# A change to a kernel

A Trainium2 kernel in raw Bass. Each change is traced through the code before it is run; then its result is given, and at the end why.

## The inputs

From the reference program:

~~~python
kernel_name = 'mk_sandwich_d1_jaxref_r4_667b44'
~~~

The reference program's inputs, by name, type and shape:

~~~text
L0_attn_x: float32 [2, 2048, 256]
L0_attn_Wq: float32 [1024, 256]
L0_attn_Wk: float32 [1024, 256]
L0_attn_Wv: float32 [1024, 256]
L0_attn_Wa: float32 [1024, 256]
L0_attn_ba: float32 [1024]
L0_attn_Wb: float32 [16, 256]
L0_attn_bb: float32 [16]
L0_attn_Wg: float32 [16, 256]
L0_attn_bg: float32 [16]
L0_attn_WaR: float32 [1024, 256]
L0_attn_baR: float32 [1024]
L0_attn_Wo: float32 [256, 1024]
L0_attn_ln_w: float32 [256]
L0_attn_ln_b: float32 [256]
L0_ffn_router_w: float32 [64, 256]
L0_ffn_e_bias: float32 [64]
L0_ffn_Wg: float32 [64, 256, 128]
L0_ffn_Wu: float32 [64, 256, 128]
L0_ffn_Wd: float32 [64, 128, 256]
L0_ffn_SWg: float32 [256, 256]
L0_ffn_SWu: float32 [256, 256]
L0_ffn_SWd: float32 [256, 256]
~~~

## The kernel

This version passes the check below. Parts that the changes do not touch are left out, as marked.

~~~python
# ... lines 1 to 4 stand in the diff
ALU = mybir.AluOpType
ACT = mybir.ActivationFunctionType
F32 = mybir.dt.float32
AX_X = mybir.AxisListType.X
P = 128
C = 64
NB = 6
NW = 2
# ... lines 13 to 16 left out
E = 64
# ... lines 18 to 21 left out
TILES = 320
TABLE = TILES * P + P
BLOCKS = 32
X_RING = 6
Y_RING = 3
ROW = 256 + 1
TAIL = 5600
PACK = 2 * 257 + 256
# ... lines 30 to 36 left out
def order_of_jobs(n, chunks):
    front, route = n + 1 < chunks, n >= 1
# ... lines 39 to 51 left out
class Order:
    def __init__(self, chunks):
        self.chunks = chunks
        self.engine, self.emptied, self.done, self.before = {}, {}, {}, {}
        self.place = {}
        for table, banks in ((SMALL, range(NB)), (WIDE, range(NB, NB + NW))):
            seen, user = collections.Counter(), {}
            signalled, ready = 0, collections.deque(banks)
            for n in range(-1, chunks):
                for kind, i in order_of_jobs(n, chunks):
# ... lines 62 to 70 left out
                    self.before[n, name] = user.get(bank)
                    self.emptied[n, name] = seen[table[kind]]
# ... lines 73 to 84 stand in the diff
    stored = sum(blank_before(m + 1) - blank_before(m) for m in range(n % 3, n + 1, 3))
    eng.wait_ge(t.sem[f"blank{n % 3}_stored"], 16 * stored)
def need(eng, t, name, value):
    if value > 0:
        eng.wait_ge(t.sem[name], value)
def wait_done(eng, t, o, n, name):
    eng.wait_ge(t.sem["front_mm" if o.engine[n, name][0] else "mm_done"], o.done[n, name])
def wait_emptied(eng, t, o, n, name):
    front, engine = o.engine[n, name]
    if engine == "out":
        eng.wait_ge(t.sem["out_emptied"], o.emptied[n, name])
    else:
        eng.wait_ge(t.sem["front_" + engine if front else engine + "_emptied"], o.emptied[n, name])
class Tensors:
    pass
def semaphores(nc, ctx, names):
    sems = {n: ctx.enter_context(nc.semaphore(n)) for n in names}
    return sems, [sems[n] for n in names]
def alloc_shared(nc, ctx):
    t = Tensors()
    def sb(name, shape, dtype=F32):
        return ctx.enter_context(nc.sbuf_tensor(name, shape, dtype))
    t.ident = sb("ident", [P, P])
    t.ps = [ctx.enter_context(nc.psum_tensor(f"bank{i}", [P, 512], F32)) for i in range(8)]
    names = ["consts_loaded", "x_loaded", "x_res_loaded",
             "mm_done", "front_mm", "dve_emptied", "act_emptied", "out_emptied", "front_dve", "front_act",
             "dve_link", "act_link", "ln_var_ready", "ln_guess_ready", "xhat_ready", "x2_made", "y_normed", "res_ready",
             "keys_squared", "norm_ready", "bg_exp_ready", "beta_ready", "key_ready",
             "coef_ready", "act_diag", "pool_diag", "restart_ready", "queries_made",
             "N_ready", "T_ready", "inv_s_ready", "inv_r_ready", "B_ready", "BR_ready", "PR_flipped", "PR_done", "O_flipped", "O_begun", "O_done",
             "scan_done", "log_ready", "dec_ready", "plus_made", "states_ready", "pool_link", "xf_ready",
# ... lines 116 to 123 stand in the diff
    t.sem, t.sems = semaphores(nc, ctx, names)
    return t
def alloc_tail(nc, ctx, t):
    def sb(name, shape, dtype=F32):
        return ctx.enter_context(nc.sbuf_tensor(name, shape, dtype))
# ... lines 129 to 132 left out
    take = carve(t.tail, TAIL)
# ... lines 134 to 137 left out
    t.shg, t.shu, t.shd = (take(512).rearrange("p (k n) -> p k n", n=256) for i in range(3))
    t.sh_sig, t.sh_h, t.sh_y = take(2 * P), take(2 * P), take(256)
    t.upper, t.ones_sq = take(P), take(P)
    t.rw = take(2 * E).rearrange("p (k n) -> p k n", n=E)
    (t.sel, t.sel_sum, t.place, t.score, t.sfc, t.work, t.page_at, t.room, t.page_top, t.total, t.rank, t.fresh,
     t.shift, pages0, pages1) = (take(E) for i in range(15))
    t.pages = [pages0, pages1]
    t.place8 = take(TOP)
    t.e_bias, t.top = take(E), take(E).rearrange("p (g n) -> p g n", n=8)
    t.gsum, t.gtop, t.grep, t.gmask = (take(8) for i in range(4))
    t.wsum = take(2)
# ... lines 149 to 159 stand in the diff
    t.bg_bias = sb("bg_bias", [P, 2, 16])
    t.lnw, t.lnb = sb("lnw", [P, 2]), sb("lnb", [P, 2])
    t.eye = sb("eye", [P, C])
# ... lines 163 to 182 stand in the diff
    t.pq = sb("pq", [P, 2, 16, C])
    t.rqplus = sb("rqplus", [P, 16, C])
    t.V, t.KRt = sb("V", [P, 16, C]), sb("KRt", [P, 16, C])
    t.bgz = sb("bgz", [P, 2, 16])
    t.beta = [sb(f"beta{i}", [P, 2, 16]) for i in range(2)]
    t.L = [sb("L_s", [P, 16, C]), sb("L_r", [P, 16, C])]
    t.T, t.N, t.Z = (sb(n, [P, 32, Q]) for n in ("T", "N", "Z"))
    t.D = t.T
    t.tri, t.step = sb("tri", [P, Q, Q]), sb("step", [P, 256])
    t.inv = [sb("inv_s", [P, 16, C]), sb("inv_r", [P, 16, C])]
    t.pqT = sb("pqT", [P, 16, 2, C])
    t.rqT = sb("rqT", [P, 16, C])
    t.kT = [sb("kT_s", [P, 16, C]), sb("kT_r", [P, 16, C])]
    t.B, t.U = sb("B", [P, 16, C]), sb("U", [P, 16, C])
    t.BR = sb("BR", [P, 16, C])
def alloc_weights(nc, ctx, t):
    t.more = ctx.enter_context(nc.sbuf_tensor("more", [P, 544], F32))
    t.tile_expert = ctx.enter_context(nc.sbuf_tensor("tile_expert", [1, 3 * P], I32))
    t.w = ctx.enter_context(nc.sbuf_tensor("w", [P, E, PACK], F32))
def alloc_experts(t):
    take = carve(t.tail, TAIL)
    t.x_slot = [take(ROW) for i in range(X_RING)]
    t.y_slot = [take(256) for i in range(Y_RING)]
    t.xT_slot, t.h_slot, t.hT_slot, t.sig_slot = ([take(n) for i in range(3)] for n in (2 * P, P, P, P + 1))
    t.term = [take(256) for i in range(4)]
    t.x2_row = take(256)
    take = carve(t.more, 544)
    t.total_row = [take(256) for i in range(2)]
    t.share, t.fin_stats, t.fin_mv, t.fin_tmp = take(8), take(6), take(2), take(2)
# ... lines 212 to 253 left out
    link(nc.vector.match_replace(out=t.grep[:], in_to_replace=t.gtop[:], in_values=t.gsum[:], imm_value=-BIG))
# ... lines 255 to 257 left out
def route_best(nc, t, link):
    link(nc.vector.max(t.gtop[:], t.sfc[:]))
    link(nc.vector.match_replace(out=t.work[:], in_to_replace=t.gtop[:], in_values=t.sfc[:], imm_value=-BIG))
    link(nc.vector.tensor_scalar(t.sel[:], t.work[:], -BIG, None, ALU.is_equal))
    nc.vector.tensor_tensor(t.sel_sum[:], t.sel_sum[:], t.sel[:], ALU.add).then_inc(t.sem["sel_ready"], 1)
def route_weights(nc, t, link, row):
    link(nc.vector.tensor_tensor(t.work[:], t.sel[:], t.score[:], ALU.mult))
# ... lines 265 to 274 stand in the diff
    link(nc.vector.scalar_tensor_tensor(out=t.shift[:], in0=after[:], scalar=float(P), in1=t.page_top[:],
                                        op0=ALU.mult, op1=ALU.subtract))
    nc.vector.tensor_tensor(t.rank[:], t.rank[:], t.page_at[:], ALU.add)
    link(nc.vector.tensor_tensor(t.place[:], t.place[:], t.shift[:], ALU.mult))
    nc.vector.tensor_tensor(t.shift[:], t.shift[:], t.fresh[:], ALU.mult)
    link(nc.vector.tensor_tensor(t.place[:], t.place[:], t.rank[:], ALU.add))
    nc.vector.scalar_tensor_tensor(out=t.room[:], in0=t.fresh[:], scalar=float(P), in1=t.room[:],
                                   op0=ALU.mult, op1=ALU.add)
    link(nc.vector.scalar_tensor_tensor(out=t.place[:], in0=t.place[:], scalar=1.0, in1=t.sel[:],
                                        op0=ALU.add, op1=ALU.mult))
    link(nc.vector.tensor_tensor(t.page_at[:], t.page_at[:], t.shift[:], ALU.add))
    nc.vector.scalar_tensor_tensor(out=t.page_top[:], in0=t.page_at[:], scalar=float(P), in1=t.room[:],
                                   op0=ALU.add, op1=ALU.add)
# ... lines 288 to 297 left out
def wait_scattered(eng, t, count, which=range(TOP)):
    for k in which:
        eng.wait_ge(t.sem[f"scattered{k}"], 16 * count)
# ... lines 301 to 316 left out
        mm = nc.tensor.matmul(ps[:, 0:256], t.sh_h[:, P * half:P * half + P], t.shd[:, half, :],
                              start=(half == 0), stop=(half == 1))
    return mm
def rank_matmuls(nc, t, ps):
    nc.tensor.matmul(ps[:, 0:E], t.upper[:, :], t.sel[:], start=True, stop=True)
    return nc.tensor.matmul(ps[:, E:2 * E], t.ones_sq[:, :], t.sel_sum[:], start=True, stop=True)
# ... lines 323 to 341 left out
        mm = nc.tensor.matmul(ps[:, 256 * m:256 * m + 256], t.ones_pair[:, :],
                              squares[:, 512 * i + 256 * m:512 * i + 256 * m + 256], start=True, stop=True)
    return mm
def key_norms(nc, t, link, sums):
    link(nc.scalar.activation(sums, sums, ACT.Ln, bias=t.tiny[:, 1:2]))
# ... lines 347 to 366 left out
def attention(nc, t, chunks, X, d):
    o = Order(chunks)
    with nc.Block() as block:
# ... lines 370 to 373 left out
        def _(sp):
            def blank_pages(n, begin, end):
                for i in range(begin, end):
                    sp.dma_start(d.table[P * i + 1:P * i + P + 1, :], t.blank[:, :]).then_inc(
                        t.sem[f"blank{n % 3}_stored"], 16)
            for n in range(chunks):
                front, route, ahead = flags(n)
                first = blank_before(n)
                blank_pages(n, first, (3 * first + blank_before(n + 1)) // 4)
                if ahead:
# ... lines 384 to 389 stand in the diff
                    sp.dma_start(t.x_res[C * b:C * b + C, :], X(n, b)).then_inc(t.sem["x_res_loaded"], 16)
                blank_pages(n, (3 * first + blank_before(n + 1)) // 4, (first + blank_before(n + 1)) // 2)
                sp.wait_ge(t.sem["N_ready"], n + 1)
                blank_pages(n, (first + blank_before(n + 1)) // 2, blank_before(n + 1))
                sp.wait_ge(t.sem["sh_ready"], n + 1)
                sp.dma_start(d.sh(n), t.sh_y[:, :]).then_inc(t.sem["sh_stored"], 16)
            sp.wait_ge(t.sem["x_loaded"], 32 * (chunks - 2))
            for n in range(chunks - 3, chunks):
# ... lines 398 to 403 stand in the diff
            def begin(n, name):
                if o.before[n, name]:
                    wait_emptied(pe, t, o, *o.before[n, name])
                return o.bank(t, n, name)
            def four(banks, unit, pairs, first=True, last=True, whole=False, rows=range(8), flip=0):
                for i in rows:
                    for m, (lhsT, rhs) in enumerate(pairs):
                        begin, end = m == 0, m == len(pairs) - 1
                        if whole:
                            begin, end = first and i == rows[0] and begin, last and i == rows[-1] and end
# ... lines 414 to 438 left out
                mm.then_inc(t.sem["front_mm"], 1)
# ... lines 440 to 457 left out
            for n in range(chunks):
                front, route, ahead = flags(n)
# ... lines 460 to 464 left out
                    mm.then_inc(t.sem["front_mm"], 1)
# ... lines 466 to 477 left out
                    gate_matmuls(nc, t, ps).then_inc(t.sem["front_mm"], 1)
# ... lines 479 to 497 left out
                mm.then_inc(t.sem["front_mm"], 1)
# ... lines 499 to 503 left out
                mm.then_inc(t.sem["front_mm"], 1)
# ... lines 505 to 512 left out
                        norm_matmul(nc, t, ps, i).then_inc(t.sem["front_mm"], 1)
                ps = begin(n, "SG")
                shared_up(nc, t, ps).then_inc(t.sem["front_mm"], 1)
# ... lines 516 to 545 left out
                wait_emptied(pe, t, o, n, "X0")
                pe.wait_ge(t.sem["inv_s_ready"], n + 1)
# ... lines 548 to 550 left out
                    ins.then_inc(t.sem["PR_done"], 1)
# ... lines 552 to 554 left out
                ps = begin(n, "SD")
                wait_emptied(pe, t, o, n, "SG")
                shared_down(nc, t, ps).then_inc(t.sem["front_mm"], 1)
                wait_emptied(pe, t, o, n, "X1")
# ... lines 559 to 572 stand in the diff
                for hp in range(8):
                    rows = t.V[:, at_out(hp):at_out(hp) + 2, :].rearrange("p b n -> p (b n)")
                    mm = nc.tensor.matmul(ps[:, 0:256], rows, t.wo[:, hp, :], start=(hp == 0), stop=(hp == 7))
                mm.then_inc(t.sem["mm_done"], 1)
                if front:
# ... lines 578 to 580 left out
        def _(dve):
            links = [0]
            def link(ins):
                links[0] += 1
                ins.then_inc(t.sem["dve_link"], 1)
                dve.wait_ge(t.sem["dve_link"], links[0])
            def mm(n, name):
                wait_done(dve, t, o, n, name)
                return o.bank(t, n, name)
# ... lines 590 to 592 left out
            def masked(n):
                dve.wait_ge(t.sem["coef_ready"], o.base("coef_ready", n + 1))
# ... lines 595 to 597 left out
                                            ALU.mult).then_inc(t.sem["dve_emptied"], 1)
            def running_sum(n, gate):
                dve.wait_ge(t.sem["log_ready"], 2 * n + gate + 1)
                nc.vector.tensor_tensor_scan(t.c[:, gate, :, :].rearrange("p u n -> p (u n)"), t.restart[:],
                                             t.z[:, gate, :], 0.0, ALU.mult, ALU.add).then_inc(t.sem["scan_done"], 1)
            masked(-1)
            for n in range(chunks):
                front, route, ahead = flags(n)
# ... lines 606 to 624 left out
                                            ALU.subtract).then_inc(t.sem["dve_emptied"], 1)
# ... lines 626 to 637 left out
                                            ALU.mult).then_inc(t.sem["dve_emptied"], 1)
# ... lines 639 to 642 left out
                                            ALU.mult).then_inc(t.sem["dve_emptied"], 1)
# ... lines 644 to 660 left out
                    dve.wait_ge(t.sem["PR_done"], 2 * n + h + 1)
                    ps = o.bank(t, n, f"PR{h}")
                    nc.vector.tensor_tensor(r, by_mixed(t.V, h), in_pairs(ps),
                                            ALU.subtract).then_inc(t.sem["dve_emptied"], 1)
# ... lines 665 to 669 left out
                if route:
                    dve.wait_ge(t.sem["sel_ready"], o.base("sel_ready", n + 1))
                    route_weights(nc, t, link, t.xrow[n % 2])
                dve.wait_ge(t.sem["O_begun"], n + 1)
                for h in range(2):
                    ps = mm(n, f"SU{h}")
                    nc.vector.tensor_tensor(by_pair(t.S, h), in_pairs(ps), by_pair(t.S, h),
                                            ALU.add).then_inc(t.sem["dve_emptied"], 1)
                if front:
# ... lines 679 to 681 left out
                    dve.wait_ge(t.sem["dec_ready"], 2 * n + 2)
# ... lines 683 to 685 left out
                    nc.vector.tensor_tensor(t.pq[:, 0, :, 1:C], t.k[:, :, 1:C], t.dec[:, 0, :, 0:C - 1], ALU.mult)
                    nc.vector.tensor_copy(t.pq[:, 0, :, 0:1], t.k[:, :, 0:1])
                for h in range(2):
                    ps = mm(n, f"RU{h}")
                    nc.vector.tensor_tensor(by_pair(t.R, h), in_pairs(ps), by_pair(t.R, h),
                                            ALU.add).then_inc(t.sem["dve_emptied"], 1)
                ps = mm(n, "OUT")
                dve.wait_ge(t.sem["x2_stored"], 16 * n + 16)
                nc.vector.tensor_tensor(t.y[:], ps[:, 0:256], t.res[n % 3][:], ALU.add).then_inc(t.sem["dve_emptied"], 1)
# ... lines 695 to 707 stand in the diff
                    route_record(nc, t, link, n)
                    count_pages(nc, t, n, link)
                wait_emptied(dve, t, o, n, "OUT")
        @block.scalar
        def _(act):
            links = [0]
            def link(ins):
                links[0] += 1
                ins.then_inc(t.sem["act_link"], 1)
                act.wait_ge(t.sem["act_link"], links[0])
            def mm(n, name):
                wait_done(act, t, o, n, name)
                return o.bank(t, n, name)
            def empty(n, name, dst):
                ps = mm(n, name)
                nc.scalar.copy(dst, blk(ps[:, :])).then_inc(t.sem["act_emptied"], 1)
            def front_copy(n, name, dst):
                ps = mm(n, name)
                nc.scalar.copy(dst, blk(ps[:, :])).then_inc(t.sem["front_act"], 1)
# ... lines 727 to 740 left out
            def exp_gate(n, gate):
                for i in range(2):
                    ps = mm(n, f"{'ar'[gate]}{i}")
                    for m in range(4):
                        hp = 4 * i + m
                        ins = nc.scalar.activation(t.z[:, gate, P * hp:P * hp + P], ps[:, P * m:P * m + P], ACT.Exp,
                                                   bias=t.neg_bias[:, gate, hp:hp + 1], scale=-1.0)
                    ins.then_inc(t.sem["front_act"], 1)
# ... lines 749 to 751 left out
            def decays(n, gate):
                act.wait_ge(t.sem["scan_done"], 2 * n + gate + 1)
                link(nc.scalar.activation(t.dec[:, gate, :, :], t.c[:, gate, :, :], ACT.Exp, scale=-1.0))
                nc.scalar.activation(t.c[:, gate, :, :], t.c[:, gate, :, :], ACT.Exp).then_inc(t.sem["dec_ready"], 1)
# ... lines 756 to 775 left out
            for n in range(chunks):
                front, route, ahead = flags(n)
                norms = o.base("ln_var_ready", n)
                need(act, t, "queries_made", o.base("queries_made", n))
                if front:
                    exp_gate(n, 0)
# ... lines 782 to 792 stand in the diff
                    nc.scalar.activation(t.beta[(n + 1) % 2][:], t.bgz[:], ACT.Exp, scale=-1.0).then_inc(t.sem["beta_ready"], 1)
                    log_gate(n, 0)
                if front:
# ... lines 796 to 798 left out
                    need(act, t, "plus_made", o.base("plus_made", n))
                    nc.scalar.activation(t.norms[:], t.k[:].rearrange("p u n -> p (u n)"),
                                         ACT.Square).then_inc(t.sem["keys_squared"], 1)
                ps = mm(n, "RT")
                nc.scalar.copy(t.xfs[:], ps[:, 0:2 * P].rearrange("p (k n) -> p k n", n=P)).then_inc(t.sem["front_act"], 1)
                if ahead:
                    layer_norm(1, norms + 4, t.xhat[:, :], t.res[(n + 2) % 3][:, :]).then_inc(t.sem["xhat_ready"], 1)
# ... lines 806 to 808 left out
                nc.scalar.activation(t.score[:], ps[:, 0:E], ACT.Exp, scale=-1.0).then_inc(t.sem["front_act"], 1)
# ... lines 810 to 812 left out
                if front:
                    front_copy(n, "q0", t.q[:, half[0], :])
                    front_copy(n, "q1", t.q[:, half[1], :])
                    for i in range(2):
                        ps = mm(n, f"NS{i}")
                        nc.scalar.activation(t.norms[:, 512 * i:512 * i + 512], ps[:, :], ACT.Relu,
                                             bias=t.tiny[:, 0:1]).then_inc(t.sem["front_act"], 1)
                    wait_emptied(act, t, o, n, "NS1")
                    key_norms(nc, t, link, t.norms[:])
                if n >= 1:
                    wait_emptied(act, t, o, n - 1, "SG")
                shared_hidden_on_scalar(nc, act, t, link, mm(n, "SG"))
                act.wait_ge(t.sem["N_ready"], n + 1)
# ... lines 826 to 853 stand in the diff
                nc.scalar.copy(t.sh_y[:], ps[:, 0:256]).then_inc(t.sem["front_act"], 1)
                wait_emptied(act, t, o, n, "SD")
                act.sem_inc(t.sem["sh_ready"], 1)
                for h in range(2):
                    empty(n, f"W{h}", t.B[:, half[h], :])
                for h in range(2):
                    act.wait_ge(t.sem["O_done"], 2 * n + h + 1)
                    nc.scalar.copy(t.V[:, half[h], :], blk(o.bank(t, n, f"O{h}")[:, :])).then_inc(t.sem["out_emptied"], 1)
# ... lines 862 to 871 left out
        def _(pool):
# ... lines 873 to 881 left out
            for n in range(chunks):
                front, route, ahead = flags(n)
# ... lines 884 to 916 left out
def first_front(nc, t, X, d, consts, late):
    with nc.Block() as block:
# ... lines 919 to 963 left out
                pool.wait_ge(t.sem["dec_ready"], g + 1)
# ... lines 965 to 974 left out
            def link(ins):
                links[0] += 1
                ins.then_inc(t.sem["dve_link"], 1)
                dve.wait_ge(t.sem["dve_link"], links[0])
# ... lines 979 to 982 left out
                    dve.wait_ge(t.sem["front_mm"], 1)
# ... lines 984 to 997 left out
                    dve.wait_ge(t.sem["front_mm"], 1 + 2 * gate + i + 1)
# ... lines 999 to 1001 left out
                        bc(t.gate_bias[:, gate, 4 * i:4 * i + 4], P), ALU.add).then_inc(t.sem["front_dve"], 1)
# ... lines 1003 to 1007 left out
            dve.wait_ge(t.sem["front_mm"], 10)
# ... lines 1009 to 1014 left out
            dve.wait_ge(t.sem["dec_ready"], 2)
# ... lines 1016 to 1022 left out
            mm.then_inc(t.sem["front_mm"], 1)
# ... lines 1024 to 1031 left out
                    mm.then_inc(t.sem["front_mm"], 1)
# ... lines 1033 to 1038 left out
                mm.then_inc(t.sem["front_mm"], 1)
            pe.wait_ge(t.sem["late_loaded"], 16 * len(late))
            pe.wait_ge(t.sem["front_dve"], 4)
            gate_matmuls(nc, t, t.ps[2]).then_inc(t.sem["front_mm"], 1)
            pe.wait_ge(t.sem["keys_squared"], 1)
            for i in range(2):
                norm_matmul(nc, t, t.ps[i], i).then_inc(t.sem["front_mm"], 1)
        @block.scalar
        def _(act):
            links = [0]
            def link(ins):
                links[0] += 1
                ins.then_inc(t.sem["act_link"], 1)
                act.wait_ge(t.sem["act_link"], links[0])
# ... lines 1053 to 1062 left out
            act.wait_ge(t.sem["front_mm"], 1)
# ... lines 1064 to 1068 left out
            for gate in range(2):
                act.wait_ge(t.sem["front_dve"], 2 * gate + 2)
                link(nc.scalar.activation(t.z[:, gate, :], t.z[:, gate, :], ACT.Exp, scale=-1.0))
                nc.scalar.activation(t.z[:, gate, :], t.z[:, gate, :], ACT.Ln, bias=1.0).then_inc(t.sem["log_ready"], 1)
            for h in range(2):
                act.wait_ge(t.sem["front_mm"], 5 + h + 1)
                ins = nc.scalar.copy(t.k[:, half[h], :], blk(t.ps[4 + h][:, :]))
            ins.then_inc(t.sem["front_act"], 1)
            for h in range(2):
                act.wait_ge(t.sem["front_mm"], 7 + h + 1)
                ins = nc.scalar.copy(t.q[:, half[h], :], blk(t.ps[6 + h][:, :]))
            ins.then_inc(t.sem["front_act"], 1)
            for gate in range(2):
                act.wait_ge(t.sem["scan_done"], gate + 1)
                link(nc.scalar.activation(t.dec[:, gate, :, :], t.c[:, gate, :, :], ACT.Exp, scale=-1.0))
                nc.scalar.activation(t.c[:, gate, :, :], t.c[:, gate, :, :], ACT.Exp).then_inc(t.sem["dec_ready"], 1)
            act.wait_ge(t.sem["front_mm"], 10)
            gate_exp(nc, t, t.ps[2]).then_inc(t.sem["bg_exp_ready"], 1)
            act.wait_ge(t.sem["tiny_ready"], 1)
            sums = t.norms[:]
            for i in range(2):
                act.wait_ge(t.sem["front_mm"], 11 + i)
# ... lines 1091 to 1093 left out
def last_tile(nc, t, d, chunks):
    before, row = t.xrow[(chunks - 1) % 2], t.xrow[chunks % 2]
# ... lines 1096 to 1103 stand in the diff
            def link(ins):
                links[0] += 1
                ins.then_inc(t.sem["dve_link"], 1)
                dve.wait_ge(t.sem["dve_link"], links[0])
# ... lines 1108 to 1114 left out
            nc.vector.tensor_tensor(t.y[:], t.x_res[:], t.y[:], ALU.add).then_inc(t.sem["x2_made"], 1)
# ... lines 1116 to 1120 left out
            route_best(nc, t, link)
            dve.wait_ge(t.sem["sel_ready"], 1)
# ... lines 1123 to 1129 stand in the diff
            link(nc.vector.tensor_copy(t.order_i[:], t.page_order[:]))
            nc.vector.tensor_scalar(t.tab_i[:], t.order_i[:], E - 1, None, ALU.bitwise_and).then_inc(t.sem["tab_ready"], 1)
# ... lines 1132 to 1134 left out
        def _(act):
            links = [0]
            def link(ins):
                links[0] += 1
                ins.then_inc(t.sem["act_link"], 1)
                act.wait_ge(t.sem["act_link"], links[0])
# ... lines 1141 to 1147 left out
            nc.scalar.dma_start(d.x2(chunks), t.y[:, :]).then_inc(t.sem["x2_stored"], 16)
            act.wait_ge(t.sem["front_mm"], 1)
            nc.scalar.copy(t.xfs[:], t.ps[0][:, 0:2 * P].rearrange("p (k n) -> p k n", n=P)).then_inc(
                t.sem["front_act"], 1)
            act.wait_ge(t.sem["front_mm"], 2)
            nc.scalar.activation(t.score[:], t.ps[1][:, 0:E], ACT.Exp, scale=-1.0).then_inc(t.sem["front_act"], 1)
            act.wait_ge(t.sem["front_mm"], 3)
# ... lines 1155 to 1159 left out
            act.wait_ge(t.sem["front_mm"], 5)
# ... lines 1161 to 1168 left out
        def _(pe):
# ... lines 1170 to 1172 left out
            mm.then_inc(t.sem["front_mm"], 1)
# ... lines 1174 to 1176 left out
            mm.then_inc(t.sem["front_mm"], 1)
            shared_up(nc, t, t.ps[3]).then_inc(t.sem["front_mm"], 1)
            pe.wait_ge(t.sem["sel_ready"], 1)
            rank_matmuls(nc, t, t.ps[2]).then_inc(t.sem["front_mm"], 1)
            pe.wait_ge(t.sem["sh_h_ready"], 1)
            shared_down(nc, t, t.ps[5]).then_inc(t.sem["front_mm"], 1)
# ... lines 1183 to 1191 left out
def experts(nc, t, d, out):
    T_bank, gu_bank, hT_bank, y_bank = (0, 1), (2, 3, 4), 5, (6, 7)
    last = TILES + 20
# ... lines 1195 to 1199 left out
    with nc.Block() as block:
        @block.sync
        def _(sp):
# ... lines 1203 to 1209 stand in the diff
                if 0 <= i < TILES:
                    sp.wait_ge(t.sem["y_ready"], i + 1)
                    sp.dma_start(d.y_table[P * i + 1:P * i + P + 1, :], t.y_slot[i % Y_RING]).then_inc(
                        t.sem[f"y_stored{i % Y_RING}"], 16)
                b = block_at(s, 24)
                if b is not None:
                    sp.wait_ge(t.sem["fin_done"], b + 1)
                    for s2 in range(2):
                        sp.dma_start(out[s2, C * b:C * b + C, :], t.total_row[b % 2][C * s2:C * s2 + C, :]).then_inc(
                            t.sem[f"out_stored{b % 2}"], 16)
                b = block_at(s, 10)
                if b is not None:
                    if b >= 2:
                        sp.wait_ge(t.sem[f"out_stored{b % 2}"], 32 * (b // 2))
                    sp.dma_start(t.total_row[b % 2], d.sh(b + 1)).then_inc(t.sem[f"sh_loaded{b % 2}"], 16)
                b = block_at(s, 16)
                if b is not None:
                    need(sp, t, "fin_done", b)
                    sp.dma_start(t.x2_row, d.x2(b + 1)).then_inc(t.sem["x2_loaded"], 16)
            for j in range(2):
                sp.wait_ge(t.sem[f"out_stored{j}"], 32 * (BLOCKS // 2))
        @block.gpsimd
        def _(pool):
            for b in range(BLOCKS):
                for j in range(Y_RING):
                    pool.wait_ge(t.sem[f"y_stored{j}"], 16 * len(range(j, closed(b) + 1, Y_RING)))
                for p in range(TOP // 2):
                    m = TOP // 2 * b + p
                    if m >= 2:
                        pool.wait_ge(t.sem["pair_added"], m - 1)
# ... lines 1240 to 1246 left out
        def _(pe):
            expert = {}
            def transpose(i):
                pe.wait_ge(t.sem[f"row_loaded{i % X_RING}"], 16 * (i // X_RING + 1))
                if i >= 2:
                    pe.wait_ge(t.sem["xT_ready"], i - 1)
# ... lines 1253 to 1255 left out
                mm.then_inc(t.sem["xT_done"], 1)
            def weights(i, begin, n):
                return t.w[:, bass.ds(expert[i], 1), begin:begin + n].rearrange("p o k -> p (o k)")
            def gate_up(i):
                expert[i] = pe.value_load(t.tile_expert[0:1, i:i + 1], min_val=0, max_val=E - 1)
                pe.wait_ge(t.sem["xT_ready"], i + 1)
                if i >= 3:
                    pe.wait_ge(t.sem["h_ready"], i - 2)
# ... lines 1264 to 1267 left out
                mm.then_inc(t.sem["gu_done"], 1)
            def turn(i):
                pe.wait_ge(t.sem["h_ready"], i + 1)
                if i >= 1:
                    pe.wait_ge(t.sem["hT_ready"], i)
                nc.tensor.transpose(t.ps[hT_bank][:, 0:P], t.h_slot[i % 3][:, :], t.ident[:, :]).then_inc(
                    t.sem["hT_done"], 1)
            def down(i):
                pe.wait_ge(t.sem["hT_ready"], i + 1)
                if i >= 2:
                    pe.wait_ge(t.sem["y_ready"], i - 1)
                nc.tensor.matmul(t.ps[y_bank[i % 2]][:, 0:256], t.hT_slot[i % 3][:, :], weights(i, 514, 256),
                                 start=True, stop=True).then_inc(t.sem["y_done"], 1)
            for s in range(TILES + 5):
# ... lines 1282 to 1288 stand in the diff
                    down(s - 5)
                if 4 <= s <= TILES + 3:
                    turn(s - 4)
        @block.scalar
        def _(act):
            links = [0]
            def link(ins):
                links[0] += 1
                ins.then_inc(t.sem["sig_link"], 1)
                act.wait_ge(t.sem["sig_link"], links[0])
            def copy_x(i):
                act.wait_ge(t.sem["xT_done"], i + 1)
                if i >= 3:
                    act.wait_ge(t.sem["gu_done"], i - 2)
                nc.scalar.copy(t.xT_slot[i % 3][:, :], t.ps[T_bank[i % 2]][:, 0:256]).then_inc(t.sem["xT_ready"], 1)
            def sigmoid(i):
                act.wait_ge(t.sem["gu_done"], i + 1)
                if i >= 3:
                    act.wait_ge(t.sem["h_ready"], i - 2)
                sig = t.sig_slot[i % 3]
                link(nc.scalar.activation(sig, t.ps[gu_bank[i % 3]][:, 0:P + 1], ACT.Exp, scale=-1.0))
                link(nc.scalar.activation(sig, sig, ACT.Ln, bias=1.0))
                nc.scalar.activation(sig, sig, ACT.Exp, scale=-1.0).then_inc(t.sem["sig_ready"], 1)
            def copy_h(i):
                act.wait_ge(t.sem["hT_done"], i + 1)
                if i >= 3:
                    act.wait_ge(t.sem["y_done"], i - 2)
                nc.scalar.copy(t.hT_slot[i % 3][:, :], t.ps[hT_bank][:, 0:P]).then_inc(t.sem["hT_ready"], 1)
# ... lines 1317 to 1332 left out
        def _(dve):
            links = [0]
            def link(ins):
                links[0] += 1
                ins.then_inc(t.sem["fin_link"], 1)
# ... lines 1338 to 1351 stand in the diff
                    dve.wait_ge(t.sem[f"y_stored{i % Y_RING}"], 16 * (i // Y_RING))
                nc.vector.tensor_scalar(t.y_slot[i % Y_RING], t.ps[y_bank[i % 2]][:, 0:256],
                                        t.share[:, i % 8:i % 8 + 1], None, ALU.mult).then_inc(t.sem["y_ready"], 1)
            def add_pair(b, p):
                m = TOP // 2 * b + p
                term, other, total = t.term[2 * (m % 2)], t.term[2 * (m % 2) + 1], t.total_row[b % 2]
                dve.wait_ge(t.sem[f"gathered{m % 2}"], 32 * (m // 2 + 1))
                link(nc.vector.tensor_tensor(term, term, other, ALU.add))
                if p == 0:
                    dve.wait_ge(t.sem[f"sh_loaded{b % 2}"], 16 * (b // 2 + 1))
                nc.vector.tensor_tensor(total, total, term, ALU.add).then_inc(t.sem["pair_added"], 1)
                dve.wait_ge(t.sem["pair_added"], m + 1)
# ... lines 1364 to 1366 left out
            def output(b):
                total = t.total_row[b % 2]
                dve.wait_ge(t.sem["fin_guess"], b + 1)
                dve.wait_ge(t.sem["fin_var"], b + 1)
# ... lines 1371 to 1377 stand in the diff
                    weigh(s - 3)
                b = block_at(s, 17)
# ... lines 1380 to 1388 left out
def clear(nc, sems):
    nc.gpsimd.dma_reset(range(sems[0].num, sems[-1].num + 1))
    nc.gpsimd.sem_clear(range(sems[0].num, sems[-1].num + 1))
    nc.all_engine_barrier()
def carve(tensor, size):
    at = [0]
    def take(n):
        begin, at[0] = at[0], at[0] + (n + 7) // 8 * 8
        assert begin + n <= size
        return tensor[:, begin:begin + n]
    return take
class Dram:
    pass
def program(nc, a, out):
    chunks = a["x"].shape[1] // C
    Xv = a["x"].rearrange("b (n t) d -> n b t d", t=C)
    d = Dram()
    d.x2_rows, d.sh_rows = (nc.dram_tensor(n, ((chunks + 1) * P, 256), F32, kind="Internal").ap() for n in ("x2_rows", "sh_rows"))
    d.table, d.y_table = (nc.dram_tensor(n, (TABLE, k), F32, kind="Internal").ap() for n, k in (("table", ROW), ("y_table", 256)))
    d.tab = nc.dram_tensor("tile_table", (1, 3 * P), I32, kind="Internal").ap()
    d.wpack, d.zeros = a["wpack"], a["blank"]
    d.x2, d.sh = (lambda n, rows=rows: rows[P * n:P * n + P, :] for rows in (d.x2_rows, d.sh_rows))
    def X(n, b):
        return Xv[n, b]
# ... lines 1413 to 1433 stand in the diff
        clear(nc, t.sems)
def layouts(np, d):
# ... lines 1436 to 1441 left out
    a["wq"], a["wk"], a["wa"], a["war"] = (kt(f("L0_attn_" + n)) for n in ("Wq", "Wk", "Wa", "WaR"))
    wv = kt(f("L0_attn_Wv")).reshape(P, 2, 8, 2, C)
    a["wv"] = wv.transpose(0, 1, 3, 2, 4).reshape(P, 2, 2, 512)
    wo = f("L0_attn_Wo").T.reshape(2, 2, 2, P, 256)
    wo = np.stack([wo[:, 0], np.roll(wo[:, 1], C, axis=2)], axis=1).reshape(8, P, 256)
# ... lines 1447 to 1460 left out
    rw = f("L0_ffn_router_w").reshape(E, 2, P, 1)
# ... lines 1462 to 1467 left out
    a["tile_of"] = tiles.astype(np.float32)
# ... lines 1469 to 1491 left out
~~~

## The check

Each version is built for the chip and then run in the instruction-level simulator with its race detector on. The run must end, and the outputs must be finite and agree with the reference within bounds. A version can fail by a data race, a semaphore race, a deadlock, NaN or inf, wrong values, a read of memory that it has not written, or a refusal by the build. The simulator fills memory that was never written with NaN and refuses most reads of bytes that still belong to an earlier tile. The race detector takes semaphore waits and drains, with what follows from them, as order. Queue order serves between TensorE's matmuls and transposes, except in the row-tile case below; on another engine it does not order a compute instruction's write after an earlier compute instruction's read, whatever the distance. It also counts as data races, when nothing orders them, two engines on one PSUM bank and 32-partition quadrant, reads included; two matmuls from different row tiles of one tiling mode into one bank and quadrant; and two Pool instructions in which different Q7 cores both read or both write the same 16 partitions, the cores being counted from each operand's start partition. A wait on an engine's compute instruction covers its earlier compute instructions. Most reads of SBUF or PSUM bytes last written under another tensor's name are refused, padding included.

## Change 1, to the kernel above

~~~diff
--- before.py
+++ after.py
@@ -1,4 +1,5 @@
 import collections
+import math
 from contextlib import ExitStack
 import concourse.bass as bass
 from concourse import mybir
@@ -73,12 +74,17 @@
                     self.place[n, name], user[bank] = bank, (n, name)
                     if kind not in HELD:
                         ready.append(bank)
+        for n in range(chunks):
+            self.emptied[n, "Z1"], self.emptied[n, "X0"] = self.emptied[n, "X0"], self.emptied[n, "Z1"]
     def bank(self, t, n, name):
         return t.ps[self.place[n, name]]
     def base(self, name, n):
         front, routed, ahead = min(n, self.chunks - 1), max(n - 1, 0), min(n, self.chunks - 2)
         return {"res_ready": ahead, "xhat_ready": ahead, "ln_var_ready": 2 * n + 2 * ahead, "plus_made": front,
                 "queries_made": front, "coef_ready": 4 * front, "sel_ready": routed}[name]
+EARLY = [(0, 4), (4, 8), (8, 12), (12, 16), (16, 19), (63, 64)]
+def load_experts(eng, t, d, begin, end, sem):
+    eng.dma_start(t.w[:, begin:end, :], d.wpack[begin:end].rearrange("e p k -> p e k")).then_inc(t.sem[sem], 16)
 def blank_before(n):
     return min(40 * n, TILES) if n < 2 else min(64 + 8 * n, TILES)
 def wait_blank(eng, t, n):
@@ -116,8 +122,8 @@
              "x2_stored", "sh_stored", "sh_ready", "sel_ready", "rec_ready",
              "late_loaded", "zeros_stored", "tiny_ready",
              "sh_sig_ready", "sh_h_ready", "tab_stored", "tab_loaded", "tab_ready", "blank0_stored", "blank1_stored", "blank2_stored",
-             "w_loaded", "xT_done", "gu_done", "hT_done", "y_done", "xT_ready", "sig_ready", "h_ready", "hT_ready", "y_ready",
-             "sig_link", "h_link", "y_stored0", "y_stored1", "y_stored2", "gathered0", "gathered1", "pair_added",
+             "w_loaded", "w_early", "xT_done", "gu_done", "hT_done", "y_done", "xT_ready", "sig_ready", "h_ready", "hT_ready", "y_ready",
+             "share_taken", "sig_link", "h_link", "y_stored0", "y_stored1", "y_stored2", "gathered0", "gathered1", "pair_added",
              "sh_loaded0", "sh_loaded1", "x2_loaded", "fin_link", "fin_var", "fin_guess", "fin_done", "out_stored0", "out_stored1"]
     names += [f"scattered{k}" for k in range(TOP)]
     names += [f"row_loaded{i}" for i in range(X_RING)]
@@ -149,11 +155,20 @@
     t.page_seen = take(3 * E).rearrange("p (k n) -> p k n", n=E)
     t.page_hit = take(3 * E).rearrange("p (k n) -> p k n", n=E)
     t.tile_of, t.page_order = take(3), take(3)
-def alloc_attention(nc, ctx, t):
+def alloc_attention(t):
+    take = carve(t.w[:, :, :].rearrange("p e k -> p (e k)"), E * PACK)
     def sb(name, shape):
-        return ctx.enter_context(nc.sbuf_tensor(name, shape, F32))
+        ap = take(math.prod(shape[1:]))
+        if len(shape) == 3:
+            return ap.rearrange("p (a b) -> p a b", b=shape[2])
+        if len(shape) == 4:
+            return ap.rearrange("p (a b c) -> p a b c", b=shape[2], c=shape[3])
+        return ap
     t.wq, t.wk, t.wa, t.war = (sb(n, [P, 2, 1024]) for n in ("wq", "wk", "wa", "war"))
     t.wv = sb("wv", [P, 2, 2, 512])
+    t.z = sb("z", [P, 2, 1024])
+    t.k, t.q = sb("k", [P, 16, C]), sb("q", [P, 16, C])
+    t.norms = sb("norms", [P, 1024])
     t.wo = sb("wo", [P, 8, 256])
     t.wbg = sb("wbg", [P, 2, 2, 16])
     t.gate_bias = sb("gate_bias", [P, 2, 8])
@@ -163,20 +178,17 @@
     t.neg_strict = sb("neg_strict", [P, C])
     t.neg_bias = sb("neg_bias", [P, 2, 8])
     t.pq_mask = sb("pq_mask", [P, 2, C])
-    t.restart = ctx.enter_context(nc.sbuf_tensor("restart", [P, 1024], mybir.dt.bfloat16))
+    t.restart = sb("restart", [P, 512]).bitcast(mybir.dt.bfloat16)
     t.ones_pair = sb("ones_pair", [P, P])
-    t.norms = sb("norms", [P, 1024])
     t.blank = sb("blank", [P, ROW])
     t.S, t.R = sb("S", [P, 16, C]), sb("R", [P, 16, C])
     t.x_new = sb("x_new", [P, 256])
     t.res = [sb(f"res{i}", [P, 256]) for i in range(3)]
     t.xhat = sb("xhat", [P, 256])
     t.xnT = sb("xnT", [P, 2, P])
-    t.z = sb("z", [P, 2, 1024])
     t.c = sb("c", [P, 2, 16, C])
     t.dec = t.z[:].rearrange("p g (u n) -> p g u n", n=C)
     t.dec_end = [sb(f"dec_end{i}", [P, 2, 16]) for i in range(2)]
-    t.k, t.q = sb("k", [P, 16, C]), sb("q", [P, 16, C])
     t.kplus_both = sb("kplus", [P, 2, 1024])
     t.kplus = [t.kplus_both[:, g, :].rearrange("p (u n) -> p u n", n=C) for g in range(2)]
     t.kminus = [t.c[:, 0, :, :], t.c[:, 1, :, :]]
@@ -265,10 +277,11 @@
     link(nc.vector.tensor_reduce(t.wsum[:, 0:1], t.work[:], AX_X, ALU.add))
     link(nc.vector.tensor_scalar(t.wsum[:, 1:2], t.wsum[:, 0:1], 1e-20, 1.0 / SCALE, ALU.add, ALU.mult))
     link(nc.vector.reciprocal(row[:, 256:257], t.wsum[:, 1:2]))
-def route_pages(nc, t, link, ps, n):
+def route_ranks(nc, t, link, ps):
+    link(nc.vector.tensor_copy(t.total[:], ps[:, E:2 * E]))
+    return nc.vector.tensor_tensor(t.rank[:], ps[:, 0:E], t.total[:], ALU.add)
+def route_pages(nc, t, link, n):
     before, after = t.pages[(n + 1) % 2], t.pages[n % 2]
-    link(nc.vector.tensor_copy(t.total[:], ps[:, E:2 * E]))
-    nc.vector.tensor_tensor(t.rank[:], ps[:, 0:E], t.total[:], ALU.add)
     link(nc.vector.tensor_tensor(t.fresh[:], t.total[:], t.room[:], ALU.is_gt))
     link(nc.vector.tensor_tensor_scan(after[:], t.ones_sq[:, 0:E], t.fresh[:], before[:, E - 1:E], ALU.mult, ALU.add))
     nc.vector.tensor_tensor(t.place[:], t.rank[:], t.room[:], ALU.is_ge)
@@ -384,6 +397,11 @@
                     need(sp, t, "res_ready", o.base("res_ready", n))
                     for b in range(2):
                         sp.dma_start(t.x_new[C * b:C * b + C, :], X(n + 2, b)).then_inc(t.sem["x_loaded"], 16)
+                if n == chunks - 1:
+                    wait_done(sp, t, o, n - 1, "V1")
+                    sp.wait_ge(t.sem["queries_made"], o.base("queries_made", n))
+                    for begin, end in EARLY:
+                        load_experts(sp, t, d, begin, end, "w_early")
                 sp.wait_ge(t.sem["x2_made"], n + 1)
                 sp.dma_start(d.x2(n), t.y[:, :]).then_inc(t.sem["x2_stored"], 16)
                 for b in range(2):
@@ -398,6 +416,7 @@
                 wait_blank(sp, t, n)
             sp.wait_ge(t.sem["x_res_loaded"], 32 * chunks)
             sp.wait_ge(t.sem["x2_stored"], 16 * chunks)
+            sp.wait_ge(t.sem["w_early"], 16 * len(EARLY))
             sp.wait_ge(t.sem["sh_stored"], 16 * chunks)
         @block.tensor
         def _(pe):
@@ -559,14 +578,14 @@
                 pe.wait_ge(t.sem["inv_r_ready"], n + 1)
                 pe.wait_ge(t.sem["BR_ready"], 2 * n + 2)
                 crossed(n, "W", mixed, [(of(t.inv[1]), of(t.BR))])
+                if route:
+                    ps = begin(n, "RK")
+                    pe.wait_ge(t.sem["sel_ready"], o.base("sel_ready", n + 1))
+                    rank_matmuls(nc, t, ps).then_inc(t.sem["front_mm"], 1)
                 wait_emptied(pe, t, o, n, "W1")
                 for ins in four(O, out_unit, [(of(t.B, at_mixed), of(t.rqT, at_pair))], first=False, whole=True):
                     ins.then_inc(t.sem["O_done"], 1)
                 crossed(n, "RU", pair, [(of(t.kT[1], at_pair), of(t.B, at_mixed))])
-                if route:
-                    ps = begin(n, "RK")
-                    pe.wait_ge(t.sem["sel_ready"], o.base("sel_ready", n + 1))
-                    rank_matmuls(nc, t, ps).then_inc(t.sem["front_mm"], 1)
                 ps = begin(n, "OUT")
                 for h in range(2):
                     wait_emptied(pe, t, o, n, f"O{h}")
@@ -695,13 +714,12 @@
                 if front:
                     wait_emptied(dve, t, o, n, "q1")
                     nc.vector.tensor_tensor(t.pq[:, 1, :, :], t.q[:], t.dec[:, 0, :, :], ALU.mult)
-                    nc.vector.tensor_tensor(t.rqplus[:], t.q[:], t.dec[:, 1, :, :], ALU.mult)
-                    nc.vector.tensor_copy(t.dec_end[(n + 1) % 2][:], t.dec[:, :, :, C - 1]).then_inc(t.sem["queries_made"], 1)
+                    nc.vector.tensor_tensor(t.rqplus[:], t.q[:], t.dec[:, 1, :, :], ALU.mult).then_inc(t.sem["queries_made"], 1)
                 if front:
                     masked(n)
                 if route:
-                    route_pages(nc, t, link, mm(n, "RK"), n)
-                    dve.sem_inc(t.sem["front_dve"], 1)
+                    route_ranks(nc, t, link, mm(n, "RK")).then_inc(t.sem["front_dve"], 1)
+                    route_pages(nc, t, link, n)
                 if route:
                     if n >= 2:
                         wait_scattered(dve, t, n - 1)
@@ -782,11 +800,12 @@
                 layer_norm(2, norms + 1, t.y[:, :], t.y[:, :]).then_inc(t.sem["y_normed"], 1)
                 for h in range(2):
                     empty(n, f"KR{h}", even_odd(t.KRt, h))
+                if front:
+                    exp_gate(n, 1)
                 layer_norm(3, norms + 2, t.xrow[n % 2][:, 0:256], t.y[:, :]).then_inc(t.sem["xf_ready"], 1)
                 if ahead:
                     layer_norm(0, norms + 3, t.res[(n + 2) % 3][:, :], t.x_new[:, :]).then_inc(t.sem["res_ready"], 1)
                 if front:
-                    exp_gate(n, 1)
                     gate_exp(nc, t, mm(n, "BG")).then_inc(t.sem["front_act"], 1)
                     wait_emptied(act, t, o, n, "BG")
                     link(nc.scalar.activation(t.bgz[:], t.bgz[:], ACT.Ln, bias=1.0))
@@ -826,28 +845,32 @@
                 def inverse_diagonal(q):
                     r = slice(Q * q, Q * q + Q)
                     return nc.scalar.copy(t.inv[0][r, :, Q * (q % 2):Q * (q % 2) + Q], t.N[r, 0:16, :])
-                inverse_diagonal(0)
-                inverse_diagonal(1)
-                for g in range(2):
+                def first_product(g):
                     ps = mm(n, f"Z{g}")
                     for j in range(2):
                         r = slice(C * j, C * j + Q)
                         ins = nc.scalar.copy(t.Z[r, 16 * g:16 * g + 16, :], ps[r, :].rearrange("p (u n) -> p u n", n=Q))
                     ins.then_inc(t.sem["act_emptied"], 1)
-                inverse_diagonal(2)
-                inverse_diagonal(3).then_inc(t.sem["inv_s_ready"], 1)
                 def lower_block(g):
                     ps = mm(n, f"X{g}")
                     for j in range(2):
                         r = slice(C * j, C * j + Q)
                         ins = nc.scalar.copy(t.inv[g][r, :, Q:2 * Q], ps[r, :].rearrange("p (u n) -> p u n", n=Q))
                     ins.then_inc(t.sem["act_emptied"], 1)
+                inverse_diagonal(0)
+                inverse_diagonal(1)
+                first_product(0)
+                inverse_diagonal(2)
+                inverse_diagonal(3).then_inc(t.sem["inv_s_ready"], 1)
                 lower_block(0)
+                first_product(1)
                 for h in range(2):
                     empty(n, f"U{h}", t.U[:, half[h], :])
                 if front:
                     decays(n, 0)
                     decays(n, 1)
+                    act.wait_ge(t.sem["dec_ready"], 2 * n + 2)
+                    link(nc.scalar.copy(t.dec_end[(n + 1) % 2][:], t.dec[:, :, :, C - 1]))
                 lower_block(1)
                 ps = mm(n, "SD")
                 need(act, t, "sh_stored", 16 * n)
@@ -1096,8 +1119,8 @@
     with nc.Block() as block:
         @block.sync
         def _(sp):
-            for e in range(0, E, 4):
-                sp.dma_start(t.w[:, e:e + 4, :], d.wpack[e:e + 4].rearrange("e p k -> p e k")).then_inc(t.sem["w_loaded"], 16)
+            for e in range(19, 63, 4):
+                load_experts(sp, t, d, e, e + 4, "w_loaded")
         @block.vector
         def _(dve):
             links = [0]
@@ -1123,7 +1146,8 @@
             route_weights(nc, t, link, row)
             dve.wait_ge(t.sem["front_mm"], 4)
             wait_scattered(dve, t, 1)
-            route_pages(nc, t, link, t.ps[2], chunks)
+            route_ranks(nc, t, link, t.ps[2])
+            route_pages(nc, t, link, chunks)
             route_record(nc, t, link, chunks)
             link(count_pages(nc, t, chunks, link))
             link(nc.vector.tensor_reduce(t.page_order[:], t.page_seen[:], AX_X, ALU.add))
@@ -1203,7 +1227,8 @@
             for s in range(last + 8):
                 if s < TILES:
                     if s >= X_RING:
-                        sp.wait_ge(t.sem["h_ready"], s - X_RING + 1)
+                        sp.wait_ge(t.sem["xT_done"], s - X_RING + 1)
+                        sp.wait_ge(t.sem["share_taken"], s - X_RING + 1)
                     sp.dma_start(t.x_slot[s % X_RING], d.table[P * s + 1:P * s + P + 1, :]).then_inc(
                         t.sem[f"row_loaded{s % X_RING}"], 16)
                 i = s - 9
@@ -1282,7 +1307,7 @@
                 if s < TILES:
                     transpose(s)
                 if s == 2:
-                    pe.wait_ge(t.sem["w_loaded"], 16 * (E // 4))
+                    pe.wait_ge(t.sem["w_loaded"], 16 * 11)
                 if 2 <= s <= TILES + 1:
                     gate_up(s - 2)
                 if s >= 5:
@@ -1338,14 +1363,18 @@
                 dve.wait_ge(t.sem["fin_link"], links[0])
             def hidden(i):
                 dve.wait_ge(t.sem["sig_ready"], i + 1)
-                dve.wait_ge(t.sem[f"row_loaded{i % X_RING}"], 16 * (i // X_RING + 1))
-                x, sig, h, ps = t.x_slot[i % X_RING], t.sig_slot[i % 3], t.h_slot[i % 3], t.ps[gu_bank[i % 3]]
-                nc.vector.tensor_tensor(t.share[:, i % 8:i % 8 + 1], sig[:, 0:1], x[:, 256:257], ALU.mult)
+                dve.wait_ge(t.sem["share_taken"], i + 1)
+                sig, h, ps = t.sig_slot[i % 3], t.h_slot[i % 3], t.ps[gu_bank[i % 3]]
+                nc.vector.tensor_tensor(t.share[:, i % 8:i % 8 + 1], sig[:, 0:1], t.share[:, i % 8:i % 8 + 1], ALU.mult)
                 if i >= 3:
                     dve.wait_ge(t.sem["hT_done"], i - 2)
                 nc.vector.tensor_tensor(h[:, :], ps[:, 1:P + 1], sig[:, 1:P + 1], ALU.mult).then_inc(t.sem["h_link"], 1)
                 dve.wait_ge(t.sem["h_link"], i + 1)
                 nc.vector.tensor_tensor(h[:, :], ps[:, P + 1:2 * P + 1], h[:, :], ALU.mult).then_inc(t.sem["h_ready"], 1)
+            def take_share(i):
+                dve.wait_ge(t.sem[f"row_loaded{i % X_RING}"], 16 * (i // X_RING + 1))
+                nc.vector.tensor_copy(t.share[:, i % 8:i % 8 + 1], t.x_slot[i % X_RING][:, 256:257]).then_inc(
+                    t.sem["share_taken"], 1)
             def weigh(i):
                 dve.wait_ge(t.sem["y_done"], i + 1)
                 if i >= Y_RING:
@@ -1371,7 +1400,11 @@
                 link(nc.vector.tensor_scalar(total, total, t.fin_mv[:, 0:1], t.fin_tmp[:, 1:2], ALU.subtract, ALU.mult))
                 dve.wait_ge(t.sem["x2_loaded"], 16 * (b + 1))
                 nc.vector.tensor_tensor(total, total, t.x2_row, ALU.add).then_inc(t.sem["fin_done"], 1)
+            for i in range(3):
+                take_share(i)
             for s in range(last):
+                if s + 3 < TILES:
+                    take_share(s + 3)
                 if s < TILES:
                     hidden(s)
                 if 3 <= s <= TILES + 2:
@@ -1413,21 +1446,20 @@
     with ExitStack() as whole:
         t = alloc_shared(nc, whole)
         alloc_tail(nc, whole, t)
-        with ExitStack() as ctx:
-            alloc_attention(nc, ctx, t)
-            consts = [(t.lnw[:], a["lnw"]), (t.lnb[:], a["lnb"]), (t.ident[:], a["ident"]), (t.wa[:], a["wa"]),
-                      (t.gate_bias[:], a["gate_bias"]), (t.war[:], a["war"]), (t.wk[:], a["wk"]), (t.wq[:], a["wq"]),
-                      (t.bg_bias[:], a["bg_bias"])]
-            late = [(t.wv[:], a["wv"]), (t.wo[:], a["wo"]), (t.wbg[:], a["wbg"]),
-                    (t.eye[:], a["eye"]), (t.neg_strict[:], a["neg_strict"]), (t.ones_pair[:], a["ones_pair"]),
-                    (t.pq_mask[:], a["pq_mask"]), (t.rw[:], a["rw"]), (t.e_bias[:], a["e_bias"]), (t.shg[:], a["shg"]),
-                    (t.shu[:], a["shu"]), (t.shd[:], a["shd"]), (t.upper[:], a["upper"]),
-                    (t.blank[:], a["blank"]), (t.tile_of[:], a["tile_of"])]
-            first_front(nc, t, X, d, consts, late)
-            clear(nc, t.sems)
-            attention(nc, t, chunks, X, d)
-            clear(nc, t.sems)
         alloc_weights(nc, whole, t)
+        alloc_attention(t)
+        consts = [(t.lnw[:], a["lnw"]), (t.lnb[:], a["lnb"]), (t.ident[:], a["ident"]), (t.wa[:], a["wa"]),
+                  (t.gate_bias[:], a["gate_bias"]), (t.war[:], a["war"]), (t.wk[:], a["wk"]), (t.wq[:], a["wq"]),
+                  (t.bg_bias[:], a["bg_bias"])]
+        late = [(t.wv[:], a["wv"]), (t.wo[:], a["wo"]), (t.wbg[:], a["wbg"]),
+                (t.eye[:], a["eye"]), (t.neg_strict[:], a["neg_strict"]), (t.ones_pair[:], a["ones_pair"]),
+                (t.pq_mask[:], a["pq_mask"]), (t.rw[:], a["rw"]), (t.e_bias[:], a["e_bias"]), (t.shg[:], a["shg"]),
+                (t.shu[:], a["shu"]), (t.shd[:], a["shd"]), (t.upper[:], a["upper"]),
+                (t.blank[:], a["blank"]), (t.tile_of[:], a["tile_of"])]
+        first_front(nc, t, X, d, consts, late)
+        clear(nc, t.sems)
+        attention(nc, t, chunks, X, d)
+        clear(nc, t.sems)
         alloc_experts(t)
         last_tile(nc, t, d, chunks)
         experts(nc, t, d, out)
~~~

### Trace

1. Hunks in order.
- `math` import.
- `Order`: swap of `emptied` for `Z1`/`X0`; new `EARLY`, `load_experts`.
- Semaphores `w_early`, `share_taken` added.
- `alloc_attention` carves from `t.w`; `z`, `k`, `q`, `norms` move up; `restart` becomes a bitcast.
- `route_ranks` split from `route_pages`.
- SP loads experts in the last chunk on `w_early`.
- PE issues `RK` before the closing O matmuls and `RU`.
- DVE: `dec_end` copy removed, `queries_made` on `rqplus`, `front_dve` on the rank add.
- ScalarE: `exp_gate(n, 1)` earlier; `Z0, X0, Z1` order; `dec_end` copy added.
- `last_tile` loads experts 19 to 62; `w_loaded` wait is `16 * 11`.
- Experts: `take_share`, new `x_slot` release.
- `program`: `w` allocated first, no inner stack.

2. Space. Peak per partition, the small tensors of `alloc_tail` beside `tail` left aside: `w` 64*770*4 = 197120, tail 22400, `more` 2176, `tile_expert` 1536, `ident` 512, together 223744 bytes. These same tensors coexisted in the experts phase before. The separate attention set is gone, so the peak is not raised.

3. Does attention fit in 49280 floats, and where? `wq..war` 0-8192, `wv` to 10240, `z` to 12288, `k`,`q` to 14336, `norms` to 15360, `wo` 17408, `wbg` 17472, `gate_bias` 17488, `bg_bias` 17520, `lnw`/`lnb` 17536, `eye` 17600, `neg_strict` 17664, `neg_bias` 17680, `pq_mask` 17808, `restart` 18320, `ones_pair` 18448, `blank` (264 padded) 18712, `S`,`R` 20760, `x_new` 21016, `res` 21784, `xhat` 22040, `xnT` 22296, `c` 24344, `dec_end` 24408, `kplus` 26456. Then `pq` 28504, `rqplus` 29528, `V`,`KRt` 31576, `bgz` 31608, `beta` 31672, `L` 33720, `T,N,Z` (Q = 32 from four slices of 128) 36792, `tri` 37816, `step` 38072, `inv` 40120, `pqT` 42168, `rqT` 43192, `kT` 45240, `B`,`U` 47288, `BR` 48312. The carve assertion holds. Expert 63 starts at 63*770 = 48510, past 48312. Experts 0 to 18 end at 14630: weights, `z`, `k`, `q` and 294 floats of `norms`. `wo` is not touched. The DMA destinations agree with that packing. `restart` is 512 fp32, so 1024 bf16, as before.

4. Coverage of `w`: `EARLY` gives 0-19 and 63; `range(19, 63, 4)` gives 19, 23, ..., 59, which is 11 transfers ending at 63. PE waits `16 * 11`. SP waits all six early transfers before the attention block ends. Nothing is unloaded. Attention and experts both write under the name `w`, so the cross-name rule is not met inside it.

5. Is anything under 0-14630 still used when the early load starts? At n = chunks-1 the uses of `z`, `k`, `q`, `norms` that are printed stand under `if front`, which is false. The last ones are in chunk chunks-2. SP waits `queries_made` = chunks-1, incremented on `rqplus`, after the reads of `q`, `k` and `dec`. The q matmuls precede it through `q1` emptied. `wv` is covered by the wait on `(n - 1, "V1")`, if V is a front job; its place is left out. ScalarE's reads of `norms` and `dec` in chunk n-1 precede `sem_inc(sh_ready)`: the `dec_end` copy is linked, and SP waited that `sh_ready` in its own trip n-1.

6. The read of `k` for `kplus` (`plus_made`) is not named by SP. Its lines, and PE's last front lines of a chunk, are left out. The coefficient matmuls need `kplus`; if V1 is issued after them, `V1` done covers that read. The printed lines neither break nor prove this, so it stays as risk.

7. `dec_end` now comes from ScalarE. Writer: `act.wait_ge(dec_ready, 2 * n + 2)`, then a linked copy. For chunk 0 that is 2, the two `decays`. A reader of the next chunk that relied on `queries_made`: DVE reaches that increment after `mm(n, "OUT")`; PE waited `O0`,`O1` emptied; ScalarE incremented `out_emptied` after the linked copy. The order follows. DVE itself has the same chain. The next overwrite of `z` is on ScalarE after its own link, and still after `queries_made`. The slot written is the one used in chunk n-1; those readers are not printed.

8. Swapped counts. ScalarE formerly emptied Z0, Z1, X0, say k, k+1, k+2. It now empties Z0, X0, Z1, and the loop gives X0 k+1 and Z1 k+2. `wait_emptied(*before)` looks the value up after the swap, so bank reuse follows too. Does PE need Z1 emptied before making X0? That would deadlock at `lower_block(0)`. X0 reads only the gate-0 half `t.Z[:, 0:16]`; the wait line is left out, but a per-gate wait is what the names `Z{g}`, `X{g}` imply. U0 then follows both.

9. `exp_gate(n, 1)` ahead of `layer_norm(3)`. The `front_act` order a0, a1, r0, r1, BG is kept. Do the r matmuls wait on `xf_ready`? The BG matmul sits at 478 under the front branch, ahead of the later unconditional front matmuls, and r was already emptied before BG. No cycle shows.

10. `RK` earlier. Its `front_mm` increment still follows SD, with no other `front_mm` between, so `done` holds. `sel_ready` comes from DVE before SU, whereas PE has already waited `BR_ready`. Bank: if RK is in the rotating six-bank ring, RU0 and RU1 are the allocations just before it, so RK's previous user is older than RU. If RK is WIDE, RU's banks are irrelevant. The table is left out; no deadlock is shown. DVE reads RK after OUT, and nothing of PE between needs that bank sooner than before.

11. `route_ranks`: `total` is linked, then `rank` is written with `front_dve` +1. Both PSUM reads precede that increment or are it. In `route_pages`, `place` reads `rank` after two links, which cover the earlier add. One `front_dve` per RK remains. Only one PSUM input per instruction.

12. Experts. `take_share` runs for 0,1,2, then s+3 while s+3 < 320: 320 increments. `hidden(0)` waits 1. At s = 100, tile 103 writes column 7; the old user, tile 95, was read by `weigh(95)` at s = 98. `hidden(99)` then waited its `h_link`, which covers that read, so the write is ordered. At s = 316 the last `take_share` was at s = 316 with tile 319. The in-place multiply waits `share_taken`.

13. `x_slot` reuse at s = 6 waits `xT_done` 1 and `share_taken` 1, the two remaining readers. Can the three-tile lookahead lock? DVE at s needs SP past step s+2, which needs `y_ready` for tile s-7, weighed at s-4. For the x2 load, SP at closed(b)+16 needs output b-1, made at closed(b-1)+17 on DVE; DVE must be able to reach it with SP only three ahead, so a gap above 3 tiles is enough. With 320 = 64 + 8*32 the spacing appears to be 8. This closes unless `closed` bunches.

14. Weighing: the reuse of `w` by early loads is the riskiest new access, closed for printed users by `wait_done(sp, t, o, n - 1, "V1")` and the `queries_made` wait. The read of `k` for `kplus` and the X0 wait are unseen. No printed line fails; a pass is expected, with a data race through step 6 as the main alternative.

Verdict before the run: it passes the check (chance of passing: 75 in 100).

### Result

The version passed the check.

## Why change 1 passed

A near version failed with a data race:

~~~text
RaceCondition: Single-core race (core 0)
WRITE(w) without proper synchronization with prior op WRITE(w) that updates w_early to 96, but this WRITE only waited on w_early >= 0. The prior op is SDMA packets on HWDGE queue of SP (qSPDynamicHW) engines 0,1,2,3,4,5,6,7,8,9,10,11,12,13,14,15 (#531 on engine 0).
Prior Instruction I-989 :  SP DMACopy out=[dt.float32@w_set+47740:[[49280, 128], [770, 2], [1, 770]]] in=[dt.float32@in_wpack_dram_set+6110720:[[770, 128], [98560, 2], [1, 770]]] queue=qSPDynamicHW mode=Copy oob_is_err=True cce_op=AluOpType.bypass single_packet=False ant_dge_precooked=True  update:S[w_early]+=16
[cut]
~~~

From that version to this one:

~~~diff
--- before.py
+++ after.py
@@ -83,5 +83,5 @@
         return {"res_ready": ahead, "xhat_ready": ahead, "ln_var_ready": 2 * n + 2 * ahead, "plus_made": front,
                 "queries_made": front, "coef_ready": 4 * front, "sel_ready": routed}[name]
-EARLY = [(0, 4), (4, 8), (8, 12), (12, 16), (16, 18), (62, 64)]
+EARLY = [(0, 4), (4, 8), (8, 12), (12, 16), (16, 19), (63, 64)]
 def load_experts(eng, t, d, begin, end, sem):
     eng.dma_start(t.w[:, begin:end, :], d.wpack[begin:end].rearrange("e p k -> p e k")).then_inc(t.sem[sem], 16)
@@ -1120,5 +1120,5 @@
         @block.sync
         def _(sp):
-            for e in range(18, 62, 4):
+            for e in range(19, 63, 4):
                 load_experts(sp, t, d, e, e + 4, "w_loaded")
         @block.vector
~~~

The tightest place is the high end of `w`, where the attention tensors are now carved. Recounted from `alloc_attention`, `BR` is the last tensor and covers floats 47288 to 48312. Expert 63 begins at 63 * 770 = 48510, so the `(63, 64)` entry of `EARLY` lies 198 floats above it. In the last chunk SP issues the early loads with nothing that orders them against that chunk's `BR` work. Only SP waits on `w_early`, at the end of its attention program, and no compute engine does, so disjoint addresses are what protects it.

The near version had `(62, 64)`. Its load started at 62 * 770 = 47740, the `w_set+47740` of I-989, and covered floats 47740 to 48312 of `BR`. The message says that a later WRITE(w) had waited only for `w_early >= 0`. The second instruction is cut off; it is likely the last chunk's write of `BR`. The deciding rule, from the check and the message, is that a write and a DMA's write over the same bytes need an order: the write waits for that DMA, or the DMA is issued behind the write.

Here expert 62 moves to `range(19, 63, 4)`, issued after the attention block. At the low end, `(16, 19)` ends at 14630, inside `norms` (14336 to 15360). Its printed uses stand under `if front`, absent in the last chunk, and the `queries_made` and `sh_ready` waits put them before the load.

The trace in hindsight. The forecast was right. Step 3 decided it: it placed `BR`'s end at 48312 and expert 63 at 48510, and both recount exactly. Step 14 ranked the low-end waits as the main risk; the near version broke at the high end, which step 3 had closed. Steps 5 to 10 rested partly on left-out lines: the place of `V1`, the read of `k` for `kplus`, the readers of `dec_end`, the X0 wait, the r matmuls, and the job order with its banks. Step 13 left `closed` open. The pass settles these for the simulator: no race or deadlock was reported. On the chip they are not run.

To carry over. When a prefetch DMA writes into a buffer that still holds carved scratch tensors, add up the carve offsets and compare both ends of each loaded range with the tensors that may still be read or written after the DMA is issued. A range that meets one needs its DMA issued behind those reads and writes, or another place; one that misses them all needs no such order.
